# A change to a kernel

A Trainium2 kernel in Tile. Each change is traced through the code before it is run; then its result is given, and at the end why.

## The inputs

From the reference program:

~~~python
kernel_name = 'mk_conv_attn_hybrid_d2_conv_nchw256_c1d509'
~~~

The reference program's inputs, by name, type and shape:

~~~text
x: float32 [8, 256, 32, 32]
L0_conv_wq: float32 [4, 64, 64]
L0_conv_wk: float32 [4, 64, 64]
L0_conv_wv: float32 [4, 64, 64]
L0_conv_w_off_dw: float32 [64, 1, 6, 6]
L0_conv_b_off_dw: float32 [64]
L0_conv_w_off_pw: float32 [2, 64]
L0_conv_cpb_w1: float32 [64, 2]
L0_conv_cpb_b1: float32 [64]
L0_conv_cpb_w2: float32 [64, 64]
L0_conv_cpb_b2: float32 [64]
L0_conv_cpb_w3: float32 [1, 64]
L0_conv_cpb_b3: float32 [1]
L0_conv_w_out: float32 [256, 256]
L0_conv_b_out: float32 [256]
L1_attn_q_weight: float32 [256, 256]
L1_ffn_router_w: float32 [8, 256]
L1_ffn_w1: float32 [8, 256, 256]
L1_ffn_b1: float32 [8, 256]
L1_ffn_w2: float32 [8, 256, 256]
L1_ffn_b2: float32 [8, 256]
~~~

## The kernel

This version passes the check below.

~~~python
from contextlib import ExitStack
import numpy as np
import concourse.bass as bass
import concourse.tile as tile
from concourse import mybir
from concourse._compat import with_exitstack
F32 = mybir.dt.float32
I32 = mybir.dt.int32
AF = mybir.ActivationFunctionType
ALU = mybir.AluOpType
AX = mybir.AxisListType
PSUM = bass.MemoryType.PSUM
P = 128
C = 256
H = W = 32
N = H * W
NJ = 64
KS = 6
E = 8
Q = 256
EPS = 1e-5
SLOTS = 256
TILES = (2 * N + E * (SLOTS - 1)) // SLOTS
_PAR = [
    ("wq", 256), ("wk", 256), ("wv", 256), ("wo", 512), ("w2", 128), ("z3", 47),
    ("dw", 36), ("dwb", 1), ("pw", 4), ("w1x", 1), ("w1y", 1), ("cb1", 1), ("cb2", 1), ("cb3", 1),
    ("bo", 2), ("rw", 64),
]
_CST = [
    ("ident", 128), ("gavg", 128), ("base", 512), ("basef", 128),
    ("gq", 1), ("cx", 1), ("cy", 8), ("rev", 64), ("eps", 1),
    ("ones", 128), ("before", 128), ("full", 32), ("upto", 64), ("tiles", 8 * TILES),
]
def _columns(spec):
    at, out = 0, {}
    for name, n in spec:
        out[name] = slice(at, at + n)
        at += n
    return out, at
PAR, NPAR = _columns(_PAR)
CST, NCST = _columns(_CST)
STEPS = 128
TURNS = STEPS // 2
LAYER1 = 56
OFFSETS = 31
FILL = 2.8
def in_order(tc):
    last = {}
    for ins in tc.nc.cur_bb.bb.instructions:
        before = last.get(ins.engine)
        if before is not None:
            tc.add_manual_dep(
                ins, before.name,
                mybir.DependencyInfo(mybir.DependencyClass.NoSync, mybir.DependencyReason.DATA),
                reason="in order",
            )
        last[ins.engine] = ins
@with_exitstack
def tile_conv_attn_hybrid(ctx: ExitStack, tc: tile.TileContext, x, par, qw, w1, w2_, b2, cst, out):
    nc = tc.nc
    NB = x.shape[0]
    cpool = ctx.enter_context(tc.tile_pool(name="const", bufs=1))
    one = ctx.enter_context(tc.tile_pool(name="one", bufs=1))
    small = ctx.enter_context(tc.tile_pool(name="small", bufs=2))
    t8 = ctx.enter_context(tc.tile_pool(name="t8", bufs=7))
    t4 = ctx.enter_context(tc.tile_pool(name="t4", bufs=1))
    t2 = ctx.enter_context(tc.tile_pool(name="t2", bufs=11))
    hpool = ctx.enter_context(tc.tile_pool(name="h", bufs=1))
    wpool = ctx.enter_context(tc.tile_pool(name="w", bufs=3))
    abpool = ctx.enter_context(tc.tile_pool(name="ab", bufs=2))
    dram = ctx.enter_context(tc.tile_pool(name="dram", bufs=3, space=bass.MemoryType.DRAM))
    ps_s = ctx.enter_context(tc.tile_pool(name="ps_s", bufs=1, space=PSUM))
    ps_h = ctx.enter_context(tc.tile_pool(name="ps_h", bufs=2, space=PSUM))
    ps_a = ctx.enter_context(tc.tile_pool(name="ps_a", bufs=1, space=PSUM))
    ps_m = ctx.enter_context(tc.tile_pool(name="ps_m", bufs=2, space=PSUM))
    def big(name):
        return t8.tile([P, 2, N], F32, tag="t8", name=name)
    def mid(name, shape=(P, N)):
        return t4.tile(list(shape), F32, tag="t4", name=name)
    def low(name, shape=(P, 2, Q)):
        return t2.tile(list(shape), F32, tag="t2", name=name)
    def psum(name):
        return ps_m.tile([P, 512], F32, tag="ps", name=name)
    def tokens(name):
        return big(name).rearrange("p a (m d) -> p (a m) d", d=C)
    def acc(name):
        return ps_a.tile([P, 2, Q], F32, tag="acc", name=name)
    def xin(b):
        return x[b].rearrange("(k p) h w -> p k (h w)", p=P)
    xb0 = big("xb")
    nc.sync.dma_start(out=xb0, in_=xin(0))
    cs = cpool.tile([P, NCST], F32, name="cs")
    nc.scalar.dma_start(out=cs, in_=cst)
    pr_ = cpool.tile([P, NPAR], F32, name="pr_")
    nc.scalar.dma_start(out=pr_, in_=par)
    qwt = cpool.tile([P, 2, C], F32, name="qwt")
    nc.sync.dma_start(out=qwt, in_=qw.rearrange("(k p) e -> p k e", p=P))
    b2t = cpool.tile([E, C], F32, name="b2t")
    nc.sync.dma_start(out=b2t, in_=b2)
    def par_(name):
        return pr_[:, PAR[name]]
    def cst_(name):
        return cs[:, CST[name]]
    ident = cst_("ident")
    eps = cst_("eps")
    wq = par_("wq").rearrange("p (k o) -> p k o", k=2)
    wk = par_("wk").rearrange("p (k o) -> p k o", k=2)
    wv = par_("wv").rearrange("p (k o) -> p k o", k=2)
    wo = par_("wo").rearrange("p (k o) -> p k o", k=2)
    rw = par_("rw").rearrange("p (k e) -> p k e", k=2)
    base = cst_("base")
    rev = cst_("rev")
    pw = par_("pw")
    pwf = cpool.tile([P, 4, 32], F32, name="pwf")
    nc.vector.tensor_copy(pwf, pw.unsqueeze(2).to_broadcast([P, 4, 32]))
    frames = [cpool.tile([P, 2, H + 2, W + 2], F32, name=f"qp{n}") for n in range(2)]
    for qp in frames:
        nc.gpsimd.memset(qp, 0.0)
    kvd = cpool.tile([P, 2, P], F32, name="kvd")
    nc.gpsimd.memset(kvd, 0.0)
    def halves(h):
        return slice(h * 512, (h + 1) * 512)
    def quarter(q):
        return slice(q * Q, (q + 1) * Q)
    def run(steps):
        for _ in steps:
            pass
    xss = [nc.dram_tensor(f"xs{n}", [TILES * SLOTS, C], F32, kind="Internal").ap() for n in range(2)]
    zero = low("zero", (P, C))
    nc.vector.memset(zero, 0.0)
    run0, run1, run2 = (cpool.tile([P, 12, E], F32, name=f"run{n}") for n in range(3))
    for r in (run0, run1, run2):
        nc.vector.memset(r, 0.0)
    def prep(xb, qp, st):
        stats = small.tile([P, 2, 2, 6], F32, name="stats")
        mv = small.tile([P, 2, 2], F32, name="mv")
        for k in range(2):
            for h in range(2):
                nc.vector.bn_stats(stats[:, k, h, :], xb[:, k, halves(h)])
            nc.vector.bn_aggr(mv[:, k, :], stats[:, k, :, :].rearrange("p h s -> p (h s)"))
            yield 0
        gm = psum("gm")
        nc.tensor.matmul(gm[:, 0:2], lhsT=cst_("gavg"), rhs=mv[:, :, 0], start=True, stop=True)
        gmean = small.tile([P, 2], F32, name="gmean")
        nc.vector.tensor_copy(gmean, gm[:, 0:2])
        dm = small.tile([P, 2], F32, name="dm")
        nc.vector.tensor_sub(dm, mv[:, :, 0], gmean)
        nc.vector.tensor_mul(dm, dm, dm)
        nc.vector.tensor_add(dm, dm, mv[:, :, 1])
        yield 0.2
        gv = psum("gv")
        nc.tensor.matmul(gv[:, 0:2], lhsT=cst_("gavg"), rhs=dm, start=True, stop=True)
        grs = small.tile([P, 2], F32, name="grs")
        nc.scalar.activation(grs, gv[:, 0:2], AF.Sqrt, bias=eps)
        yield 0.2
        nc.vector.reciprocal(grs, grs)
        xn = xb
        for k in range(2):
            nc.vector.tensor_scalar(
                xn[:, k, :], xb[:, k, :], gmean[:, k : k + 1], grs[:, k : k + 1], ALU.subtract, ALU.mult
            )
            yield 0
        for k in range(2):
            for h in range(2):
                qs = psum("qs")
                nc.tensor.matmul(qs, lhsT=wq[:, k, :], rhs=xn[:, k, halves(h)], start=True, stop=True)
                nc.scalar.copy(
                    qp[:, k, 1 + 16 * h : 17 + 16 * h, 1 : W + 1], qs.rearrange("p (y x) -> p y x", x=W)
                )
            yield 1.7
        oc = one.tile([P, 2, 8, 8], F32, name="oc")
        dw = par_("dw")
        for t in range(KS * KS):
            ky, kx = divmod(t, KS)
            for k in range(2):
                tap = qp[:, k, ky : ky + 29 : 4, kx : kx + 29 : 4]
                if t == 0:
                    nc.vector.tensor_scalar(oc[:, k], tap, dw[:, 0:1], par_("dwb"), ALU.mult, ALU.add)
                else:
                    nc.vector.scalar_tensor_tensor(
                        oc[:, k], tap, dw[:, t : t + 1], oc[:, k], ALU.mult, ALU.add
                    )
            if t % 2:
                yield 0
        oa = one.tile([P, 2, NJ], F32, name="oa")
        nc.scalar.activation(oa, oc.rearrange("p k y x -> p k (y x)"), AF.Gelu)
        yield 0
        op = psum("op")
        for g in range(2):
            for c in range(2):
                nc.tensor.matmul(
                    op.rearrange("p (c k g j) -> p c k g j", c=2, k=2, g=2)[:, c, :, g, :],
                    lhsT=pw[:, 2 * g + c : 2 * g + c + 1].to_broadcast([P, P]), rhs=oa, start=True, stop=True,
                )
        gk = one.tile([P, 640], F32, name="gk")
        nc.scalar.activation(gk[:, 0:512], op, AF.Tanh)
        opf = psum("opf")
        nc.tensor.matmul(
            opf[:, 0:128].rearrange("p (k j) -> p k j", k=2),
            lhsT=pwf.rearrange("p a x -> p (a x)"), rhs=oa, start=True, stop=True,
        )
        nc.scalar.activation(gk[:, 512:640], opf[:, 0:128], AF.Tanh)
        yield 1.2
        nc.vector.scalar_tensor_tensor(gk[:, 0:512], gk[:, 0:512], 4.0, base, ALU.mult, ALU.add)
        nc.vector.scalar_tensor_tensor(gk[:, 512:640], gk[:, 512:640], 4.0, cst_("basef"), ALU.mult, ALU.add)
        nc.vector.tensor_scalar(gk, gk, 2.0 / 7.0, -1.0, ALU.mult, ALU.add)
        ft = one.tile([P, 2 * NJ], F32, name="ft")
        nc.vector.tensor_scalar(ft, gk[:, 512:640], -1.0, cst_("gq"), ALU.mult, ALU.add)
        fl = one.tile([P, 2 * NJ], F32, name="fl")
        nc.scalar.activation(fl, ft, AF.Abs)
        nc.scalar.activation(fl, fl, AF.Ln, bias=1.0)
        yield 0
        nc.vector.tensor_scalar(ft, ft, 0.0, 2.0, ALU.is_ge, ALU.mult)
        nc.vector.scalar_tensor_tensor(ft, ft, -1.0, fl, ALU.add, ALU.mult)
        yield 0
        fp = psum("fp")
        nc.tensor.transpose(fp[:, 0:128], ft, ident)
        fr = one.tile([P, 2, 64], F32, name="fr")
        fpv = fp[:, 0:128].rearrange("p (g c x) -> p c g x", g=2, c=2)
        nc.vector.tensor_copy(fr[:, 0].rearrange("p (g x) -> p g x", g=2), fpv[:, 0])
        nc.vector.tensor_copy(
            fr[:, 1].rearrange("p (h g y) -> p h g y", h=2, g=2),
            fpv[:, 1].rearrange("p g (h y) -> p h g y", h=2),
        )
        fd = dram.tile([2, NJ, P], F32, name="fd")
        nc.sync.dma_start(out=fd.rearrange("k j f -> (k j) f"), in_=fr.rearrange("p c f -> p (c f)"))
        st["fd"] = fd
        yield 0.2
        nc.vector.tensor_scalar(gk[:, 0:512], gk[:, 0:512], 1.0, 16.0, ALU.add, ALU.mult)
        hx = one.tile([P, 256], F32, name="hx")
        nc.scalar.activation(hx, gk[:, 0:256], AF.Abs, bias=cst_("cx"))
        nc.scalar.activation(hx, hx, AF.Relu, bias=1.0, scale=-1.0)
        yield 0
        wt = big("wt")
        wt = wt.rearrange("p a (t f) -> p (a t) f", f=256)
        cy = cst_("cy")
        for t in range(8):
            nc.scalar.activation(wt[:, t, :], gk[:, 256:512], AF.Abs, bias=cy[:, t : t + 1])
            if t % 2:
                w2_ = wt[:, t - 1 : t + 1, :]
                nc.scalar.activation(w2_, w2_, AF.Relu, bias=1.0, scale=-1.0)
                nc.gpsimd.tensor_tensor(w2_, w2_, hx.unsqueeze(1).to_broadcast([P, 2, 256]), ALU.mult)
                yield 0
        xt = big("xt")
        xt = xt.rearrange("p a (t k c) -> p (a t) k c", k=2, c=P)
        for u in range(4):
            tp = psum("tp")
            tpv = tp.rearrange("p (t k c) -> p t k c", k=2, c=P)
            for t in range(2):
                for k in range(2):
                    c0 = (2 * u + t) * P
                    nc.tensor.transpose(tpv[:, t, k, :], xn[:, k, c0 : c0 + P], ident)
            nc.vector.tensor_copy(xt[:, 2 * u : 2 * u + 2], tpv)
            yield 0.6
        kv = psum("kv")
        for k in range(2):
            for t in range(8):
                nc.tensor.matmul(
                    kv[:, k * P : (k + 1) * P], lhsT=xt[:, t, k, :], rhs=wt[:, t, k * P : (k + 1) * P],
                    start=(t == 0), stop=(t == 7),
                )
        for g in range(2):
            d = slice(g * 64, (g + 1) * 64)
            nc.vector.tensor_copy(
                kvd[d].rearrange("p k (q g m) -> p k q g m", q=4, g=2)[:, :, :, g, :],
                kv[d, 0:256].rearrange("p (k j) -> p k j", k=2)[:, :, d].rearrange("p k (m q) -> p k q m", q=4),
            )
        yield 3.8
        kp = psum("kp")
        for k in range(2):
            nc.tensor.matmul(kp[:, k * P : (k + 1) * P], lhsT=wk[:, k, :], rhs=kvd[:, k, :], start=True, stop=True)
        for k in range(2):
            nc.tensor.matmul(
                kp[:, (2 + k) * P : (3 + k) * P], lhsT=kvd[:, k, :], rhs=wv[:, k, :], start=True, stop=True
            )
        kd = small.tile([P, 2, P], F32, name="kd")
        nc.vector.tensor_scalar(kd, kp[:, 0:256].rearrange("p (k j) -> p k j", k=2), 0.125, None, ALU.mult)
        vt = small.tile([P, 2, P], F32, name="vt")
        nc.vector.tensor_copy(vt, kp[:, 256:512].rearrange("p (k j) -> p k j", k=2))
        st.update(kd=kd, vt=vt, qp=qp)
        yield 1
    def terms(st, k, h, part):
        fd = st["fd"].rearrange("k (s r) f -> k r s f", r=2)
        ta = abpool.tile([P, 16, 2, 32], F32, name="ta")
        tb = abpool.tile([P, 16, 2, 16], F32, name="tb")
        taf = ta.rearrange("p s g x -> p s (g x)")
        tbf = tb.rearrange("p s g y -> p s (g y)")
        ss = slice(part * 16, (part + 1) * 16)
        for r in range(2):
            rs = slice(64 * r, 64 * r + 64)
            nc.sync.dma_start(out=taf[rs], in_=fd[k, r, ss, 0:64].partition_broadcast(64))
            nc.sync.dma_start(out=tbf[rs], in_=fd[k, r, ss, 64 + 32 * h : 96 + 32 * h].partition_broadcast(64))
        def scale():
            nc.scalar.activation(taf, taf, AF.Identity, bias=par_("cb1"), scale=par_("w1x"))
            nc.vector.tensor_scalar(tbf, tbf, par_("w1y"), None, ALU.mult)
        return (ta, tb), scale
    def first_layer(terms_, n):
        ta, tb = terms_
        h1 = hpool.tile([P, 2, 16, W], F32, name="h1", bufs=4)
        nc.gpsimd.tensor_tensor(
            h1,
            ta[:, n].unsqueeze(2).to_broadcast([P, 2, 16, W]),
            tb[:, n].unsqueeze(3).to_broadcast([P, 2, 16, W]),
            ALU.add,
        )
        nc.scalar.activation(h1, h1, AF.Relu)
        return h1
    def second_layer(h1):
        h2p = ps_h.tile([P, 2, 512], F32, tag="h2p", name="h2p")
        for r, g in ((0, 0), (1, 1), (0, 1), (1, 0)):
            rs, gs = slice(64 * r, 64 * r + 64), slice(64 * g, 64 * g + 64)
            nc.tensor.matmul(
                h2p[gs, r, :], lhsT=par_("w2")[rs, gs], rhs=h1[rs, g].rearrange("p y x -> p (y x)"),
                start=True, stop=True, tile_position=(64 * r, 64 * g),
            )
        h2 = hpool.tile([P, 2, 512], F32, name="h2", bufs=8)
        nc.vector.tensor_scalar(h2, h2p, par_("cb2"), 0.0, ALU.add, ALU.max)
        return h2
    def third_layer(st, k, h, part, h2s):
        if part == 0:
            st["sim"] = ps_s.tile([P, 512], F32, tag="sim", name="sim")
            nc.tensor.matmul(
                st["sim"].rearrange("p (y x) -> p y x", x=W),
                lhsT=st["kd"][:, k, :],
                rhs=st["qp"][:, k, 1 + 16 * h : 17 + 16 * h, 1 : W + 1],
                start=True, stop=False,
            )
        sim = st["sim"]
        for u in range(2):
            m = 2 * part + u
            for q in range(4):
                nc.tensor.matmul(
                    sim[32 * q : 32 * q + 32, :], lhsT=par_("z3")[:, 15 - m : 47 - m],
                    rhs=h2s[2 * u + q // 2][:, q % 2, :],
                    start=False, stop=(m == 15), tile_position=(0, 32 * q),
                )
        if part < 7:
            return None
        ss = low("ss", (P, 512))
        nc.scalar.activation(ss, sim, AF.Identity, bias=par_("cb3"))
        return ss
    def softmax(st, k, h, ss, o):
        ex = low("ex", (P, 4, 128))
        def each_head(src, op, name):
            part = small.tile([P, 32], F32, name=name + "p")
            nc.vector.tensor_reduce(part, src.rearrange("p c (j m) -> p (c j) m", m=16), AX.X, op)
            head = small.tile([P, 8], F32, name=name)
            nc.vector.tensor_reduce(
                head.rearrange("p (c g) -> p c g", g=2),
                part.rearrange("p (c q g) -> p c g q", q=4, g=2), AX.X, op,
            )
            return head
        def combine(src, head, op):
            for c in range(4):
                nc.vector.tensor_tensor(
                    ex[:, c].rearrange("p (q g m) -> p q g m", q=4, g=2),
                    src[:, c].rearrange("p (q g m) -> p q g m", q=4, g=2),
                    head[:, 2 * c : 2 * c + 2].unsqueeze(1).unsqueeze(3).to_broadcast([P, 4, 2, 16]), op,
                )
        def turn(src, name):
            tp = psum(name)
            for i in range(4):
                nc.tensor.transpose(tp[:, i * P : (i + 1) * P], src[:, i * P : (i + 1) * P], ident)
            return tp
        lt = turn(ss, "lt").rearrange("p (c j) -> p c j", j=128)
        combine(lt, each_head(lt, ALU.max, "mx"), ALU.subtract)
        nc.scalar.activation(ex, ex, AF.Exp)
        yield 0.6
        sm = each_head(ex, ALU.add, "sm")
        nc.vector.reciprocal(sm, sm)
        combine(ex, sm, ALU.mult)
        yield 0
        at = low("at", (P, 512))
        nc.scalar.copy(at, turn(ex.rearrange("p c j -> p (c j)"), "at_"))
        yield 0.6
        ov = psum("ov")
        nc.tensor.matmul(ov, lhsT=st["vt"][:, k, :], rhs=at, start=True, stop=True)
        nc.vector.tensor_copy(o[:, k, halves(h)], ov)
        yield 0.85
    def statistics(src, mv, pair):
        for m in (2 * pair, 2 * pair + 1):
            s6 = small.tile([P, 6], F32, name="ls6")
            nc.vector.bn_stats(s6, src[:, m, :])
            nc.vector.bn_aggr(mv[:, m, :], s6)
    def normalize(src, dst, mv):
        rs = small.tile([P, 8], F32, name="lrs")
        nc.scalar.activation(rs, mv[:, :, 1], AF.Sqrt, bias=eps)
        yield 0
        nc.vector.reciprocal(rs, rs)
        sh = small.tile([P, 8], F32, name="lsh")
        nc.vector.scalar_tensor_tensor(sh, mv[:, :, 0], -1.0, rs, ALU.mult, ALU.mult)
        for m in range(8):
            nc.scalar.activation(
                dst[:, m, :], src[:, m, :], AF.Identity, bias=sh[:, m : m + 1], scale=rs[:, m : m + 1]
            )
            if m % 4 == 3:
                yield 0
        return rs, sh
    def by_channels(src, dst):
        for h in range(2):
            for k in range(2):
                tp = psum("bp")
                for m in range(4):
                    nc.tensor.transpose(
                        tp[:, m * P : (m + 1) * P], src[:, 4 * h + m, k * P : (k + 1) * P], ident
                    )
                nc.scalar.copy(dst[:, k, halves(h)], tp)
            yield 1.2
    def attention(b, st, last, o, rt):
        x = big("x")
        nc.sync.dma_start(out=x, in_=xin(b))
        for k in range(2):
            nc.scalar.activation(x[:, k, :], x[:, k, :], AF.Identity, bias=par_("bo")[:, k : k + 1])
        yield from softmax(st, 1, 1, last, o)
        x1 = tokens("x1")
        mv = small.tile([P, 8, 2], F32, name="lmv")
        for pair in range(5):
            if pair < 4:
                wp = psum("wp").rearrange("p (u c) -> p u c", u=2)
                for u in range(2):
                    ts = slice((2 * pair + u) * P, (2 * pair + u + 1) * P)
                    for k in range(2):
                        nc.tensor.matmul(
                            wp[:, u, :], lhsT=o[:, k, ts], rhs=wo[:, k, :],
                            start=(u == 0 and k == 0), stop=False, skip_group_check=True,
                        )
                    for k in range(2):
                        nc.tensor.matmul(
                            wp[:, u, k * P : (k + 1) * P], lhsT=x[:, k, ts], rhs=ident,
                            start=False, stop=True, skip_group_check=True,
                        )
                nc.scalar.copy(x1[:, 2 * pair : 2 * pair + 2, :], wp)
            if pair:
                statistics(x1, mv, pair - 1)
            yield 2.6 if pair < 4 else 0
        tt = tokens("tt")
        yield from normalize(x1, tt, mv)
        tn = big("tn")
        yield from by_channels(tt, tn)
        qt = big("qt")
        for h in range(2):
            for e in range(2):
                qs = psum("q1")
                for k in range(2):
                    nc.tensor.matmul(
                        qs, lhsT=qwt[:, k, e * P : (e + 1) * P], rhs=tn[:, k, halves(h)],
                        start=(k == 0), stop=(k == 1),
                    )
                nc.scalar.copy(qt[:, e, halves(h)], qs)
                yield 1.7
        mv = small.tile([P, 8, 2], F32, name="lmv")
        sg = None
        for n in range(18):
            if n < 16:
                q, mp = divmod(n, 4)
                ap = psum("ap").rearrange("p (u i) -> p u i", u=2)
                for u in range(2):
                    m0 = (2 * mp + u) * P
                    for k in range(2):
                        nc.tensor.matmul(
                            ap[:, u, :], lhsT=tn[:, k, m0 : m0 + P], rhs=qt[:, k, quarter(q)],
                            start=(k == 0), stop=(k == 1),
                        )
                sg_, sg = sg, low("sg")
                nc.scalar.activation(sg, ap, AF.Sigmoid)
            else:
                sg_, sg = sg, None
            if n % 4 == 1 and n > 1:
                statistics(x1, mv, n // 4 - 1)
            if sg_ is not None:
                q, mp = divmod(n - 1, 4)
                if mp == 0:
                    vp = acc("vp")
                for u in range(2):
                    m = 2 * mp + u
                    for i in range(2):
                        nc.tensor.matmul(
                            vp[:, i, :], lhsT=sg_[:, u, i * P : (i + 1) * P], rhs=tt[:, m, :],
                            start=(m == 0 and i == 0), stop=(m == 7), skip_group_check=True,
                        )
                if mp == 3:
                    xs = x1[:, 2 * q : 2 * q + 2, :]
                    nc.vector.tensor_tensor(xs, xs, vp, ALU.add)
            yield 1.7 * (n < 16) + 1.7 * (0 < n < 17)
        ut = tokens("ut")
        rs, sh = yield from normalize(x1, ut, mv)
        un = big("un")
        yield from by_channels(ut, un)
        nc.vector.tensor_scalar(rs, rs, 1.0, None, ALU.add)
        for m in range(8):
            nc.scalar.activation(
                x1[:, m, :], x1[:, m, :], AF.Identity, bias=sh[:, m : m + 1], scale=rs[:, m : m + 1]
            )
            if m == 3:
                yield 0
        yield from route(un, rt)
        ct = rt.pop("ct")
        xu = dram.tile([N, C], F32, name="xu")
        xuv = xu.rearrange("(m p) c -> p m c", p=P)
        for pair in range(4):
            yp = psum("yp").rearrange("p (u c) -> p u c", u=2)
            for u in range(2):
                m = 2 * pair + u
                nc.tensor.matmul(
                    yp[:, u, :], lhsT=ct[:, m * P : (m + 1) * P], rhs=b2t,
                    start=(u == 0), stop=True, skip_group_check=True,
                )
            xs = x1[:, 2 * pair : 2 * pair + 2, :]
            nc.vector.tensor_tensor(xs, xs, yp, ALU.add)
            nc.sync.dma_start(out=xuv[:, 2 * pair : 2 * pair + 2, :], in_=xs)
            if pair % 2:
                yield 1.7
        xs, group = xss[b % 2], f"slots{b}"
        for m in range(8):
            for c in range(2):
                col = 8 * c + m
                sent = nc.gpsimd.indirect_dma_start(
                    out=xs[:, :], out_offset=bass.IndirectOffsetOnAxis(ap=rt["slot"][:, col : col + 1], axis=0),
                    in_=ut[:, m, :], in_offset=None,
                )
                if m or c:
                    tc.declare_no_dep(sent.ins, group=group, reason="other slots")
                tc.add_to_no_dep_group(group, sent.ins)
            if m % 2:
                yield 0
        rt.update(xs=xs, xu=xu)
    def route(un, rt):
        def t(name, shape=(P, 8, E)):
            return one.tile(list(shape), F32, name=name)
        def s(name):
            return one.tile([P, 8], F32, name=name)
        def wide(a):
            return a.unsqueeze(2).to_broadcast([P, 8, E])
        def held(name, shape, dtype=F32):
            return small.tile(list(shape), dtype, name=name, bufs=3)
        revv = rev.rearrange("p (m e) -> p m e", e=E)
        lq = psum("lq")
        for k in range(2):
            for q in range(4):
                nc.tensor.matmul(
                    lq[32 * q : 32 * q + 32, 0:Q], lhsT=rw[:, k, :], rhs=un[:, k, quarter(q)],
                    start=(k == 0), stop=(k == 1), tile_position=(0, 32 * q),
                )
        lqs = low("lqs", (P, Q))
        nc.scalar.copy(lqs, lq[:, 0:Q])
        yield 1
        lp = psum("lp")
        for c in range(2):
            nc.tensor.transpose(lp[:, c * P : (c + 1) * P], lqs[:, c * P : (c + 1) * P], ident)
        pb = t("pb")
        nc.vector.tensor_copy(
            pb.rearrange("p (q c) e -> p q c e", c=2),
            lp[:, 0:Q].rearrange("p (c q e) -> p q c e", c=2, q=4)[:, :, :, 0:E],
        )
        m0 = s("m0")
        nc.vector.tensor_reduce(m0, pb, AX.X, ALU.max)
        nc.vector.tensor_tensor(pb, pb, wide(m0), ALU.subtract)
        nc.scalar.activation(pb, pb, AF.Exp)
        yield 0.3
        def pick(name):
            m = held("m" + name, (P, 8))
            nc.vector.tensor_reduce(m, pb, AX.X, ALU.max)
            oh = t("oh" + name)
            nc.vector.tensor_tensor(oh, pb, wide(m), ALU.is_equal)
            nc.vector.tensor_tensor(oh, oh, revv, ALU.mult)
            first = s("f" + name)
            nc.vector.tensor_reduce(first, oh, AX.X, ALU.max)
            nc.vector.tensor_tensor(oh, revv, wide(first), ALU.is_equal)
            return m, oh
        nc.vector.tensor_reduce(m0, pb, AX.X, ALU.add)
        nc.vector.reciprocal(m0, m0)
        nc.vector.tensor_tensor(pb, pb, wide(m0), ALU.mult)
        m1, oh1 = pick("1")
        yield 0
        nc.vector.scalar_tensor_tensor(pb, oh1, -2.0, pb, ALU.mult, ALU.add)
        m2, oh2 = pick("2")
        nc.vector.tensor_tensor(run0[:, 4:12], oh1, oh2, ALU.add)
        yield 0
        inc = t("inc")
        nc.vector.tensor_tensor(run1[:, 4:12], run0[:, 4:12], run0[:, 3:11], ALU.add)
        nc.vector.tensor_tensor(run2[:, 4:12], run1[:, 4:12], run1[:, 2:10], ALU.add)
        nc.vector.tensor_tensor(inc, run2[:, 4:12], run2[:, 0:8], ALU.add)
        den = s("den")
        nc.vector.tensor_tensor(den, m1, m2, ALU.add)
        nc.vector.tensor_scalar(den, den, 1e-12, None, ALU.max)
        nc.vector.reciprocal(den, den)
        nc.vector.tensor_tensor(m1, m1, den, ALU.mult)
        nc.vector.tensor_tensor(m2, m2, den, ALU.mult)
        yield 0
        cnt = psum("cnt")
        cv = cnt[:, 0:64].rearrange("p (m e) -> p m e", e=E)
        nc.tensor.matmul(cv, lhsT=cst_("before"), rhs=run0[:, 4:12], start=True, stop=False, skip_group_check=True)
        nc.tensor.matmul(cv, lhsT=cst_("ones"), rhs=inc, start=False, stop=True, skip_group_check=True)
        nc.tensor.matmul(cnt[:, 64:72], lhsT=cst_("ones"), rhs=inc[:, 7, :], start=False, stop=True, skip_group_check=True)
        before = t("before")
        nc.vector.tensor_copy(before, cv)
        need = t("need", (P, E, 4))
        nc.vector.tensor_tensor(
            need, cnt[:, 64:72].unsqueeze(2).to_broadcast([P, E, 4]),
            cst_("full").rearrange("p (e n) -> p e n", n=4), ALU.is_gt,
        )
        need_ = s("need_")
        nc.vector.tensor_reduce(need_, need, AX.X, ALU.add)
        upto = t("upto")
        nc.vector.tensor_tensor(
            upto, need_.unsqueeze(1).to_broadcast([P, E, E]), cst_("upto").rearrange("p (e f) -> p e f", f=E), ALU.mult
        )
        end = s("end")
        nc.vector.tensor_reduce(end, upto, AX.X, ALU.add)
        yield 0.8
        cw = t("cw")
        nc.vector.tensor_tensor(cw, oh1, wide(m1), ALU.mult)
        cw2 = t("cw2")
        nc.vector.tensor_tensor(cw2, oh2, wide(m2), ALU.mult)
        nc.vector.tensor_tensor(cw, cw, cw2, ALU.add)
        base = s("base")
        nc.vector.tensor_tensor(base, end, need_, ALU.subtract)
        at = t("place")
        nc.vector.scalar_tensor_tensor(
            at, base.unsqueeze(1).to_broadcast([P, 8, E]), float(SLOTS), before, ALU.mult, ALU.add
        )
        place = t("place_", (P, 16))
        for c, oh in enumerate((oh1, oh2)):
            nc.vector.tensor_tensor(oh, oh, at, ALU.mult)
            nc.vector.tensor_reduce(place[:, 8 * c : 8 * c + 8], oh, AX.X, ALU.add)
        slot = held("slot", (P, 16), I32)
        nc.vector.tensor_copy(slot, place)
        yield 0
        which = t("which", (P, TILES, E))
        nc.vector.tensor_tensor(
            which, end.unsqueeze(1).to_broadcast([P, TILES, E]),
            cst_("tiles").rearrange("p (t e) -> p t e", e=E), ALU.is_le,
        )
        expert = t("expert", (P, TILES))
        nc.vector.tensor_reduce(expert, which, AX.X, ALU.add)
        nc.vector.tensor_scalar(expert, expert, float(E - 1), None, ALU.min)
        expert_ = held("expert_", (P, TILES), I32)
        nc.vector.tensor_copy(expert_, expert)
        ct = t4.tile([E, N], F32, tag="t4", name="ct")
        for h in range(2):
            cp = psum("cp")
            for m in range(4):
                nc.tensor.transpose(cp[0:E, m * P : (m + 1) * P], cw[:, 4 * h + m, :], ident)
            nc.vector.tensor_copy(ct[:, halves(h)], cp[0:E, :])
        yield 1
        rt.update(ct=ct, slot=slot, expert=expert_, w=(m1, m2))
    PAUSE = None
    def experts(b, rt):
        xs, xu, slot = rt["xs"], rt["xu"], rt["slot"]
        yv = dram.tile([TILES * SLOTS, C], F32, name="ys")
        tiles = {}
        def fetch(t):
            e = nc.sync.value_load(rt["expert"][0:1, t : t + 1], min_val=0, max_val=E - 1)
            f1 = wpool.tile([P, 2 * C + 2], F32, name="w1")
            nc.sync.dma_start(out=f1, in_=w1[bass.ds(e, 1)].rearrange("e p c -> (e p) c"))
            xl = low("xl")
            nc.sync.dma_start(out=xl, in_=xs[t * SLOTS : (t + 1) * SLOTS, :].rearrange("(s p) c -> p s c", p=P))
            f2 = wpool.tile([P, 2 * C], F32, name="w2")
            nc.sync.dma_start(out=f2, in_=w2_[bass.ds(e, 1)].rearrange("e p c -> (e p) c"))
            tiles[t] = [f1, f2, xl]
        yield PAUSE
        yield PAUSE
        fetch(0)
        yield PAUSE
        for n in range(TILES + 2):
            if n >= 2:
                _, f2, ht = tiles.pop(n - 2)
                yp = psum("yp").rearrange("p (s c) -> p s c", s=2)
                for s in range(2):
                    for f in range(2):
                        nc.tensor.matmul(
                            yp[:, s, :], lhsT=ht[:, f, s * P : (s + 1) * P], rhs=f2[:, f * C : (f + 1) * C],
                            start=(f == 0), stop=(f == 1),
                        )
                yt = low("yt")
                nc.vector.tensor_copy(yt, yp)
                nc.sync.dma_start(
                    out=yv[(n - 2) * SLOTS : (n - 1) * SLOTS, :].rearrange("(s p) c -> p s c", p=P), in_=yt
                )
                yield 1.7
            if n + 1 < TILES:
                fetch(n + 1)
            if 1 <= n <= TILES:
                f1, _, xg = tiles[n - 1]
                hp = psum("hp").rearrange("p (f i) -> p f i", f=2)
                for f in range(2):
                    for k in range(2):
                        nc.tensor.matmul(
                            hp[:, f, :], lhsT=f1[:, k * C + f * P : k * C + (f + 1) * P], rhs=xg[:, k, :],
                            start=(k == 0), stop=(k == 1),
                        )
                ht = low("ht")
                for f in range(2):
                    nc.scalar.activation(ht[:, f, :], hp[:, f, :], AF.Gelu, bias=f1[:, 2 * C + f : 2 * C + f + 1])
                tiles[n - 1][2] = ht
                yield 1.7
            if n < TILES:
                xl = tiles[n][2]
                tp = psum("tp").rearrange("p (k i) -> p k i", k=2)
                for k in range(2):
                    for s in range(2):
                        nc.tensor.transpose(tp[:, k, s * P : (s + 1) * P], xl[:, s, k * P : (k + 1) * P], ident)
                xg = low("xg")
                nc.scalar.copy(xg, tp)
                tiles[n][2] = xg
                yield 0.6
                if n < TILES - 1:
                    yield PAUSE
        yield PAUSE
        yield PAUSE
        yield PAUSE
        got, sums = {}, {}
        for n in range(6):
            if n >= 2:
                xl = sums.pop(n - 2)
                tp = psum("op").rearrange("p (k i) -> p k i", k=2)
                for k in range(2):
                    for u in range(2):
                        nc.tensor.transpose(tp[:, k, u * P : (u + 1) * P], xl[:, u, k * P : (k + 1) * P], ident)
                ot = low("ot")
                nc.scalar.copy(ot, tp)
                nc.sync.dma_start(
                    out=out[b].rearrange("(k p) h w -> p k (h w)", p=P)[:, :, quarter(n - 2)], in_=ot
                )
                yield 0.6
            if 1 <= n <= 4:
                xl, gs = got.pop(n - 1)
                for c in range(2):
                    for u in range(2):
                        m = 2 * (n - 1) + u
                        nc.vector.scalar_tensor_tensor(
                            xl[:, u, :], gs[c][:, u, :], rt["w"][c][:, m : m + 1], xl[:, u, :], ALU.mult, ALU.add
                        )
                sums[n - 1] = xl
            if n < 4:
                xl = low("xc")
                nc.sync.dma_start(out=xl, in_=xu.rearrange("(m p) c -> p m c", p=P)[:, 2 * n : 2 * n + 2, :])
                gs = [low(f"g{c}") for c in range(2)]
                for u in range(2):
                    for c in range(2):
                        col = 8 * c + 2 * n + u
                        nc.gpsimd.indirect_dma_start(
                            out=gs[c][:, u, :], out_offset=None, in_=yv[:, :],
                            in_offset=bass.IndirectOffsetOnAxis(ap=slot[:, col : col + 1], axis=0),
                        )
                got[n] = xl, gs
            if n < 5:
                yield PAUSE
    class Side:
        def __init__(self, prep_steps):
            self.prep, self.taken, self.waiting, self.left = prep_steps, 0, [], True
        def step(self, due):
            while self.waiting:
                w = next(self.waiting[0], None)
                if w is not None:
                    return w
                self.waiting.pop(0)
            if self.left and self.taken < due:
                w = next(self.prep, None)
                self.taken += 1
                self.left = w is not None
                return w or 0
            return 0
        def finish(self):
            while self.left or self.waiting:
                self.step(1 << 30)
    sts, os_ = [{} for _ in range(NB)], {}
    run(prep(xb0, frames[0], sts[0]))
    total = NB * STEPS
    table, scale = terms(sts[0], 0, 0, 0)
    scale()
    h1s = [first_layer(table, n) for n in range(2)]
    h2s, side = [], None
    main, taken, mixtures = iter(()), 0, []
    def place(t):
        b, s = divmod(t, STEPS)
        return b, s // 64, s // 32 % 2
    def routed(b, st, ss, o):
        rt = {}
        yield from attention(b, st, ss, o, rt)
        mixtures.append(experts(b, rt))
    def logits(t):
        nonlocal main, taken
        b, k, h = place(t)
        ss = third_layer(sts[b], k, h, t // 4 % 8, h2s[:4])
        del h2s[:4]
        if ss is None:
            return None
        if (k, h) == (0, 0):
            os_[b] = big("o")
        if (k, h) == (1, 1):
            main, taken = routed(b, sts[b], ss, os_.pop(b)), 0
        else:
            return softmax(sts[b], k, h, ss, os_[b])
    def mix(most):
        spent = 0
        while mixtures and spent < most:
            w = next(mixtures[0], "end")
            if w == "end":
                mixtures.pop(0)
            elif w is PAUSE:
                break
            else:
                spent += w
        return spent
    for n in range(NB * TURNS):
        b, i = divmod(n, TURNS)
        if i == 0:
            steps = iter(())
            if b + 1 < NB:
                xb = big("xb")
                nc.sync.dma_start(out=xb, in_=xin(b + 1))
                steps = prep(xb, frames[(b + 1) % 2], sts[b + 1])
            side = Side(steps)
        if b == 0 and i in (8, 16):
            nc.sync.dma_start(
                out=xss[i // 8 - 1].rearrange("(t p) c -> p t c", p=P),
                in_=zero.unsqueeze(1).to_broadcast([P, TILES * SLOTS // P, C]),
            )
        ahead = (n // 8 + 1) * 16
        if ahead < total:
            if n % 8 == 3:
                b_, k_, h_ = place(ahead)
                coming, scale = terms(sts[b_], k_, h_, ahead // 16 % 2)
            elif n % 8 == 5:
                scale()
            elif n % 8 == 7:
                table = coming
        h1s_ = h1s
        if n + 1 < NB * TURNS:
            h1s = [first_layer(table, (2 * n + 2 + r) % 16) for r in range(2)]
        h2s += [second_layer(h1) for h1 in h1s_]
        ready = n % 2 == 0 and n and logits(2 * n - 1)
        spent = 0
        while taken < (i + 1) * LAYER1 // TURNS:
            spent += next(main, 0)
            taken += 1
        spent += side.step(OFFSETS * (i + 1) // 40 if i < 44 else OFFSETS + (i - 43))
        if ready:
            side.waiting.append(ready)
        mix(FILL - spent)
        if i == TURNS - 1:
            side.finish()
            run(main)
    logits(total - 1)
    for _ in main:
        mix(1.7)
    while mixtures:
        mix(4.0)
    in_order(tc)
def _blocks(mats):
    a = np.zeros((P, len(mats) // 2, P), np.float32)
    for n, m in enumerate(mats):
        k, g = divmod(n, 2)
        a[g * 64 : (g + 1) * 64, k, g * 64 : (g + 1) * 64] = m
    return a.reshape(P, -1)
def _params(i):
    def twice(a):
        a = np.asarray(a).reshape(64, -1)
        return np.concatenate([a, a], 0)
    wide = np.zeros((P, 47), np.float32)
    pw = np.zeros((P, 2, 2), np.float32)
    for g in range(2):
        wide[g * 64 : (g + 1) * 64, 15 + 16 * g] = i["L0_conv_cpb_w3"][0]
        pw[g * 64 : (g + 1) * 64, g, :] = i["L0_conv_w_off_pw"].T
    w2 = i["L0_conv_cpb_w2"].T
    router = np.zeros((C, 32), np.float32)
    router[:, :E] = i["L1_ffn_router_w"].T
    cols = {
        "wq": _blocks([m.T for m in i["L0_conv_wq"]]),
        "wk": _blocks([m.T for m in i["L0_conv_wk"]]),
        "wv": _blocks([m.T for m in i["L0_conv_wv"]]),
        "wo": i["L0_conv_w_out"].T.reshape(2, P, C).transpose(1, 0, 2).reshape(P, 2 * C),
        "w2": _blocks([w2, w2]),
        "z3": wide,
        "dw": twice(i["L0_conv_w_off_dw"]),
        "dwb": twice(i["L0_conv_b_off_dw"]),
        "pw": pw.reshape(P, 4),
        "w1x": twice(i["L0_conv_cpb_w1"][:, 0]),
        "w1y": twice(i["L0_conv_cpb_w1"][:, 1]),
        "cb1": twice(i["L0_conv_cpb_b1"]),
        "cb2": twice(i["L0_conv_cpb_b2"]),
        "cb3": np.broadcast_to(i["L0_conv_cpb_b3"].reshape(1, 1), (P, 1)),
        "bo": i["L0_conv_b_out"].reshape(2, P).T,
        "rw": router.reshape(2, P, 32).transpose(1, 0, 2).reshape(P, 64),
    }
    return np.concatenate([cols[n] for n, _ in _PAR], 1)
def _constants():
    p = np.arange(P)
    j = np.arange(NJ)
    grid = np.stack([j % 8, j // 8])
    cols = {
        "ident": np.eye(P),
        "gavg": (p[:, None] // 8 == p[None, :] // 8) / 8.0,
        "base": np.broadcast_to(np.repeat(grid[:, None, :], 4, 1).reshape(1, 512), (P, 512)),
        "basef": np.tile(grid[(p // 32) % 2], (1, 2)),
        "gq": (2.0 * (p % 32) / 31.0 - 1.0)[:, None],
        "cx": (-0.5 - p % 32)[:, None],
        "cy": -0.5 - (4 * np.arange(8)[None, :] + p[:, None] // 32),
        "rev": np.broadcast_to(np.tile(E - np.arange(E), 8)[None, :], (P, 64)),
        "eps": np.full((P, 1), EPS),
        "ones": np.ones((P, P)),
        "before": (p[:, None] < p[None, :]) - 1.0,
        "full": np.broadcast_to(np.tile(SLOTS * np.arange(4), E)[None, :], (P, 32)),
        "upto": np.broadcast_to((np.arange(E)[None, :] <= np.arange(E)[:, None]).reshape(1, 64), (P, 64)),
        "tiles": np.broadcast_to(np.repeat(np.arange(TILES), E)[None, :], (P, 8 * TILES)),
    }
    return np.concatenate([cols[n].astype(np.float32) for n, _ in _CST], 1)
def arrays_of(inputs):
    i = {k: np.asarray(v) for k, v in inputs.items()}
    def rows(a):
        return a.reshape(E, 2, P, C).transpose(0, 2, 1, 3).reshape(E, P, 2 * C)
    b1 = i["L1_ffn_b1"].reshape(E, 2, P).transpose(0, 2, 1)
    return {
        "in_x": i["x"], "in_par": _params(i), "in_qw": i["L1_attn_q_weight"],
        "in_w1": np.concatenate([rows(i["L1_ffn_w1"]), b1], 2), "in_w2": rows(i["L1_ffn_w2"]),
        "in_b2": i["L1_ffn_b2"], "in_cst": _constants(),
    }
def kernel(**inputs):
    import concourse.bacc as bacc
    from concourse.bass_utils import run_bass_kernel_spmd
    arrays = {k: np.ascontiguousarray(v) for k, v in arrays_of(inputs).items()}
    nc = bacc.Bacc("TRN2", target_bir_lowering=False, num_devices=1)
    args = [
        nc.dram_tensor(name, a.shape, mybir.dt.from_np(a.dtype), kind="ExternalInput").ap()
        for name, a in arrays.items()
    ]
    out = nc.dram_tensor("out_x", arrays["in_x"].shape, F32, kind="ExternalOutput").ap()
    with tile.TileContext(nc) as tc:
        tile_conv_attn_hybrid(tc, *args, out)
    r = run_bass_kernel_spmd(nc, [arrays], core_ids=[0])
    return r.results[0]["out_x"]
~~~

## The check

Each version is built for the chip and then run in the instruction-level simulator with its race detector on. The run must end, and the outputs must be finite and agree with the reference within bounds. A version can fail by a data race, a semaphore race, a deadlock, NaN or inf, wrong values, a read of memory that it has not written, or a refusal by the build. The simulator fills memory that was never written with NaN and refuses most reads of bytes that still belong to an earlier tile. Tile gives a tile its slot at its first write; tiles of one tag take their slots in the order in which the code first writes them, while other ready work may be reordered; a deadlock over slots is found when the kernel is built.

## Change 1, to the kernel above

~~~diff
--- before.py
+++ after.py
@@ -42,7 +42,7 @@
 STEPS = 128
 TURNS = STEPS // 2
 LAYER1 = 56
-OFFSETS = 31
+OFFSETS = 32
 FILL = 2.8
 def in_order(tc):
     last = {}
@@ -118,6 +118,23 @@
         nc.gpsimd.memset(qp, 0.0)
     kvd = cpool.tile([P, 2, P], F32, name="kvd")
     nc.gpsimd.memset(kvd, 0.0)
+    ncb2 = cpool.tile([P, 1], F32, name="ncb2")
+    nc.vector.tensor_scalar(ncb2, par_("cb2"), -1.0, None, ALU.mult)
+    lin = cpool.tile([P, 2], F32, name="lin")
+    lin_ = cpool.tile([P, 2], F32, name="lin_")
+    lp = psum("lin")
+    nc.tensor.matmul(lp[:, 0:1], lhsT=par_("w2"), rhs=par_("w1y"), start=True, stop=True)
+    nc.vector.tensor_copy(lin_[:, 0:1], lp[:, 0:1])
+    nc.vector.tensor_copy(lin_[:, 1:2], par_("cb2"))
+    lp = psum("lin")
+    nc.tensor.matmul(
+        lp[:, 0:2], lhsT=par_("z3")[:, 15:16].to_broadcast([P, P]), rhs=lin_, start=True, stop=True
+    )
+    even, odd = slice(0, 64), slice(64, 128)
+    nc.vector.memset(lin[even, 0:1], 0.0)
+    nc.vector.tensor_copy(lin[even, 1:2], par_("cb3")[even])
+    nc.vector.tensor_copy(lin[odd, 0:1], lp[odd, 0:1])
+    nc.vector.tensor_tensor(lin[odd, 1:2], lp[odd, 1:2], par_("cb3")[odd], ALU.add)
     def halves(h):
         return slice(h * 512, (h + 1) * 512)
     def quarter(q):
@@ -225,7 +242,20 @@
         fd = dram.tile([2, NJ, P], F32, name="fd")
         nc.sync.dma_start(out=fd.rearrange("k j f -> (k j) f"), in_=fr.rearrange("p c f -> p (c f)"))
         st["fd"] = fd
+        c3 = small.tile([P, 2, 2, 16], F32, name="c3")
+        fdv = fd.rearrange("k (m q) (x h g y) -> q g m k h x y", q=4, x=2, h=2, g=2)
+        for q in range(4):
+            for g in range(2):
+                r0 = 32 * q + 16 * g
+                for k in range(2):
+                    nc.sync.dma_start(out=c3[r0 : r0 + 16, k], in_=fdv[q, g, :, k, :, 1, :])
+        st["c3"] = c3
         yield 0.2
+        yield 0
+        nc.vector.tensor_scalar(
+            c3.rearrange("p k h y -> p (k h y)"), c3.rearrange("p k h y -> p (k h y)"),
+            lin[:, 0:1], lin[:, 1:2], ALU.mult, ALU.add,
+        )
         nc.vector.tensor_scalar(gk[:, 0:512], gk[:, 0:512], 1.0, 16.0, ALU.add, ALU.mult)
         hx = one.tile([P, 256], F32, name="hx")
         nc.scalar.activation(hx, gk[:, 0:256], AF.Abs, bias=cst_("cx"))
@@ -282,30 +312,43 @@
     def terms(st, k, h, part):
         fd = st["fd"].rearrange("k (s r) f -> k r s f", r=2)
         ta = abpool.tile([P, 16, 2, 32], F32, name="ta")
-        tb = abpool.tile([P, 16, 2, 16], F32, name="tb")
+        nb = abpool.tile([P, 16, 2, 16], F32, name="nb")
+        nc_ = abpool.tile([P, 2, 8, 16], F32, name="nc")
         taf = ta.rearrange("p s g x -> p s (g x)")
-        tbf = tb.rearrange("p s g y -> p s (g y)")
+        nbf = nb.rearrange("p s g y -> p s (g y)")
         ss = slice(part * 16, (part + 1) * 16)
         for r in range(2):
             rs = slice(64 * r, 64 * r + 64)
             nc.sync.dma_start(out=taf[rs], in_=fd[k, r, ss, 0:64].partition_broadcast(64))
-            nc.sync.dma_start(out=tbf[rs], in_=fd[k, r, ss, 64 + 32 * h : 96 + 32 * h].partition_broadcast(64))
+            nc.sync.dma_start(out=nbf[rs], in_=fd[k, r, ss, 64 + 32 * h : 96 + 32 * h].partition_broadcast(64))
         def scale():
             nc.scalar.activation(taf, taf, AF.Identity, bias=par_("cb1"), scale=par_("w1x"))
-            nc.vector.tensor_scalar(tbf, tbf, par_("w1y"), None, ALU.mult)
-        return (ta, tb), scale
+            nc.vector.tensor_scalar(nbf, nbf, par_("w1y"), -1.0, ALU.mult, ALU.mult)
+        def second():
+            cps = [psum("cp") for _ in range(2)]
+            for r, g in ((0, 0), (1, 1), (0, 1), (1, 0)):
+                rs, gs = slice(64 * r, 64 * r + 64), slice(64 * g, 64 * g + 64)
+                nc.tensor.matmul(
+                    cps[r][gs, 0:P], lhsT=par_("w2")[rs, gs], rhs=nb[rs, 1::2, g, :],
+                    start=True, stop=True, tile_position=(64 * r, 64 * g),
+                )
+            for r in range(2):
+                nc.scalar.activation(
+                    nc_[:, r].rearrange("p s y -> p (s y)"), cps[r][:, 0:P], AF.Identity, bias=ncb2
+                )
+        return (ta, nb, nc_), scale, second
     def first_layer(terms_, n):
-        ta, tb = terms_
+        ta, nb, _ = terms_
         h1 = hpool.tile([P, 2, 16, W], F32, name="h1", bufs=4)
-        nc.gpsimd.tensor_tensor(
-            h1,
-            ta[:, n].unsqueeze(2).to_broadcast([P, 2, 16, W]),
-            tb[:, n].unsqueeze(3).to_broadcast([P, 2, 16, W]),
-            ALU.add,
-        )
+        a = ta[:, n].unsqueeze(2).to_broadcast([P, 2, 16, W])
+        b = nb[:, n].unsqueeze(3).to_broadcast([P, 2, 16, W])
+        if n % 2:
+            nc.vector.tensor_tensor(h1, a, b, ALU.max)
+            return h1, terms_[2][:, :, n // 2]
+        nc.gpsimd.tensor_tensor(h1, a, b, ALU.subtract)
         nc.scalar.activation(h1, h1, AF.Relu)
-        return h1
-    def second_layer(h1):
+        return h1, None
+    def second_layer(h1, nc_):
         h2p = ps_h.tile([P, 2, 512], F32, tag="h2p", name="h2p")
         for r, g in ((0, 0), (1, 1), (0, 1), (1, 0)):
             rs, gs = slice(64 * r, 64 * r + 64), slice(64 * g, 64 * g + 64)
@@ -314,7 +357,13 @@
                 start=True, stop=True, tile_position=(64 * r, 64 * g),
             )
         h2 = hpool.tile([P, 2, 512], F32, name="h2", bufs=8)
-        nc.vector.tensor_scalar(h2, h2p, par_("cb2"), 0.0, ALU.add, ALU.max)
+        if nc_ is None:
+            nc.scalar.activation(h2, h2p, AF.Relu, bias=par_("cb2"))
+            return h2
+        nc.vector.tensor_tensor(
+            h2.rearrange("p r (y x) -> p r y x", x=W), h2p.rearrange("p r (y x) -> p r y x", x=W),
+            nc_.unsqueeze(3).to_broadcast([P, 2, 16, W]), ALU.max,
+        )
         return h2
     def third_layer(st, k, h, part, h2s):
         if part == 0:
@@ -337,7 +386,10 @@
         if part < 7:
             return None
         ss = low("ss", (P, 512))
-        nc.scalar.activation(ss, sim, AF.Identity, bias=par_("cb3"))
+        nc.vector.tensor_tensor(
+            ss.rearrange("p (y x) -> p y x", x=W), sim.rearrange("p (y x) -> p y x", x=W),
+            st["c3"][:, k, h, :].unsqueeze(2).to_broadcast([P, 16, W]), ALU.add,
+        )
         return ss
     def softmax(st, k, h, ss, o):
         ex = low("ex", (P, 4, 128))
@@ -767,8 +819,9 @@
     sts, os_ = [{} for _ in range(NB)], {}
     run(prep(xb0, frames[0], sts[0]))
     total = NB * STEPS
-    table, scale = terms(sts[0], 0, 0, 0)
+    table, scale, second = terms(sts[0], 0, 0, 0)
     scale()
+    second()
     h1s = [first_layer(table, n) for n in range(2)]
     h2s, side = [], None
     main, taken, mixtures = iter(()), 0, []
@@ -821,15 +874,17 @@
         if ahead < total:
             if n % 8 == 3:
                 b_, k_, h_ = place(ahead)
-                coming, scale = terms(sts[b_], k_, h_, ahead // 16 % 2)
+                coming, scale, second = terms(sts[b_], k_, h_, ahead // 16 % 2)
             elif n % 8 == 5:
                 scale()
+            elif n % 8 == 6:
+                second()
             elif n % 8 == 7:
                 table = coming
         h1s_ = h1s
         if n + 1 < NB * TURNS:
             h1s = [first_layer(table, (2 * n + 2 + r) % 16) for r in range(2)]
-        h2s += [second_layer(h1) for h1 in h1s_]
+        h2s += [second_layer(*h1) for h1 in h1s_]
         ready = n % 2 == 0 and n and logits(2 * n - 1)
         spent = 0
         while taken < (i + 1) * LAYER1 // TURNS:
~~~

### Trace

1. Hunks in order.
 - `OFFSETS` goes from 31 to 32, which alters side pacing.
 - Setup adds const tiles `ncb2`, `lin`, `lin_` and two `ps` PSUM tiles named "lin".
 - `prep` adds `c3` (pool `small`, [P,2,2,16]), 16 DMAs from `fd`, one yield and one scaling.
 - `terms` renames `tb` to `nb`, negates its scale, and adds tile `nc` and `second()`, which takes two `ps` tiles.
 - `first_layer` moves odd n to VectorE with `max`; even n subtracts on GpSimd.
 - `second_layer` takes `nc_`: even uses ScalarE Relu, odd uses VectorE max.
 - `third_layer` adds `c3` in place of `cb3`.
 - The main loop calls `second()` at `n % 8 == 6`.

2. Is the algebra right for odd n? `nb` = -w1y·y, so the old h1 is relu(a - nb) = max(a, nb) - nb. The old h2 is relu(W2·max - W2·nb + cb2). With nc = W2·nb - cb2, which is what `bias=ncb2` gives, this equals max(W2·max, nc) - nc. The new h2 is therefore too large by nc, and the logits must gain -W3·nc, which for r = g is W3·cb2 + (W3·W2·w1y)·y. For even n, subtracting `nb` then Relu, then Relu with `cb2`, is the old form.

3. Does `lin` hold those two numbers? `lhsT=par_("w2")` is block-diagonal w2.T, so lp[:,0] = W2·w1y in both halves. `lin_` = [W2·w1y, cb2]. Column 15 of `z3` is w3 on partitions 0-63 and zero on 64-127 (the g=1 copy sits in column 31). The broadcast lhsT gives every output row one sum over 64 channels, with no double count. Odd rows get [slope, const + cb3]; even rows get [0, cb3]. Every byte of `lin` is written. `lin[odd,1:2]` has one PSUM and one SBUF input, both starting at partition 64, so neither the one-PSUM-input rule nor the quadrant rule is touched.

4. Are the odd steps really on partitions 64-127 of `sim`? The logits use `h2s[2 * u + q // 2]`; four h2 tiles belong to one part, so step t = 4·part + 2u + q//2 and its parity is q//2. q = 2, 3 write rows 64-127 through `sim[32 * q : 32 * q + 32, :]`. The parity passed to `first_layer` is `(2n+2+r) % 16`, hence r; the initial call uses n = 0, 1. Parities agree.

5. Does `c3` use the same row order? `z3[:, 15 - m : 47 - m]` puts w3 for g in column m + 16g, so the row is 32q + 16g + m. j = 2s + r = 8·part + 4u + 2(q//2) + q%2 = 4m + q. `c3` writes `r0 = 32*q + 16*g`, with m as the partition and the source split `(m q)`. Row format in `fd`: f = 64x + 32h + 16g + y, where x=1 is the y-coordinate half; `fr[:, 1]` is laid out "h g y" and the old `terms` slice `64 + 32 * h` agrees. Source and destination are both [16,2,16]. The 8 (q,g) pairs cover all 128 rows for both k.

6. Who orders `c3`? The `fd` write, the DMAs and the `tensor_scalar` all touch tracked tiles. DMA order on a queue is not completion, but the tile dependency supplies the wait. The partition is dim 0 of each destination. `c3` has two slots, one per image; image b's last read is at turn 0 of image b+1, and the third image's write comes about 30 prep steps later. No slot cycle results.

7. Does pacing still deliver `fd`? Yields before it: 2+1+1+2+2+18 = 26, then 27 to 30, and the `fd` yield is 31. For i = 39, due = 32·40//40 = 32. `terms` for the next image is called at i = 59, where due is 48; softmax steps delay a few turns only. The total prep is about 42 yields, and `side.finish()` closes any rest at i = 63.

8. Can `second()` deadlock on `ps_m`, which has two slots? It holds both until the two activations. Is any other `ps` tile alive across a yield? `ap`, `wp`, `lt`, `at_`, `ov`, `cnt`, `kp`, `hp` and `yp` are all last read before their yield. Program order per engine (`in_order`) is then consistent: four matmuls, two ScalarE reads. Row tile 0 writes only `cps[0]` and row tile 1 only `cps[1]`, so the bank rule for different row tiles holds.

9. Indices of `nc_`: `nb[rs, 1::2, g, :]` gives odd s as s' = n//2; the output is at partitions g, tile r. `second_layer` puts (g, channel) on partitions and r in the free dim, reading `terms_[2][:, :, n // 2]` of shape [P,2,16]. These match. Lifetimes: loaded at n%8=3, scaled at 5, `second` at 6, first used at 7. The previous table's `nc_` is read last at n%8=7 and is overwritten only at the following group's successor. Two slots suffice.

10. Is the matmul with out `[64, 128]` and rhs `[64, 8, 16]` accepted? The element counts agree at 128 and order is row-major on both sides. Other calls match ranks by rearranging the output or the rhs; the builder's check is not printed, so this stays a residual risk.

11. Operand legality: `nc.vector.tensor_tensor(h1, a, b, ALU.max)` reads two SBUF tiles from partition 0. The h2 max and the `ss` add each have one PSUM input, fp32. Patterns have at most three free dims, as `combine` uses on VectorE.

12. Space, in bytes per partition, rounded to 32.
 - const: 5792+6272+2048+1024+512+18496+1024+1152 = 36320.
 - `one`: 9408.
 - `small`: 5504 + 576 = 6080.
 - t8: 57344; t4: 4096; t2: 22528.
 - h: 16384+32768 = 49152.
 - w: (2080+2048)·3 = 12384; ab: 12288.
 - Sum 209600. Added: nc 2048, c3 512, three small const tiles 96 = 2656. New sum 212256.
 The Trainium skill's page on SBUF gives 224 - 16 = 208 KiB, or 212992. It fits with 736 bytes left; a handful of builder constants should still fit.

13. PSUM: sim 1 bank, h2p 2·2, acc 1, ps 2 = 8 banks, unchanged, since the new tiles share tag "ps".

14. Weighing: the algebra for r = g, row order, slots and lifetimes close. Remaining risks are the rank mismatch in step 10 and the thin space margin in step 12, both build refusals. The riskiest new access is the read of `c3` by the `ss` add, closed by the row match `r0 = 32 * q + 16 * g` and the scaling in `prep` before `kd` is formed. A pass is forecast.

Verdict before the run: it passes the check (chance of passing: 84 in 100).

### Result

The version passed the check. It also gave the right result on a Trainium2 chip.

## Why change 1 passed

A near version failed with a data race:

~~~text
PsumBankConflict: PSUM bank conflict (core 0): PE WRITE(t2_374) and the earlier PE WRITE(t2_374) both use PSUM bank 7, partitions 64-95, and nothing orders them: the earlier instruction is PE instruction #52 and engine PE is only synchronized with PE instructions through #50. PSUM collision: two Tensor Engine matmuls from different row tiles (stationary operands at SBUF partitions 64 and 0, tiling mode 64x64) write the same PSUM bank quadrant (partitions 64-127 and 64-127) without ordering. The PE array runs different row tiles of one tiling mode concurrently; on trn2 this is NRT error 1004 (PSUM_COLLISION) at 4 or more fp32 columns per matmul and silently wrong sums at 1-2 columns.
[cut]
~~~

From that version to this one:

~~~diff
--- before.py
+++ after.py
@@ -326,12 +326,15 @@
             nc.vector.tensor_scalar(nbf, nbf, par_("w1y"), -1.0, ALU.mult, ALU.mult)
         def second():
-            tp = psum("t2")
+            cps = [psum("cp") for _ in range(2)]
             for r, g in ((0, 0), (1, 1), (0, 1), (1, 0)):
                 rs, gs = slice(64 * r, 64 * r + 64), slice(64 * g, 64 * g + 64)
                 nc.tensor.matmul(
-                    tp[gs, P * r : P * r + P], lhsT=par_("w2")[rs, gs], rhs=nb[rs, 1::2, g, :],
+                    cps[r][gs, 0:P], lhsT=par_("w2")[rs, gs], rhs=nb[rs, 1::2, g, :],
                     start=True, stop=True, tile_position=(64 * r, 64 * g),
                 )
-            nc.scalar.activation(nc_.rearrange("p r s y -> p (r s y)"), tp[:, 0:Q], AF.Identity, bias=ncb2)
+            for r in range(2):
+                nc.scalar.activation(
+                    nc_[:, r].rearrange("p s y -> p (s y)"), cps[r][:, 0:P], AF.Identity, bias=ncb2
+                )
         return (ta, nb, nc_), scale, second
     def first_layer(terms_, n):
~~~

The riskiest place is `second()`. Its four matmuls form two row tiles, r = 0 and r = 1, and each row tile writes both partition halves through `gs`. The near version put both in one tile: `tp[gs, P * r : P * r + P]`. The two r ranges start 512 bytes apart, so both lie in one 2 KiB bank. The message reports two PE writes to bank 7, partitions 64-127, with stationary operands at partitions 64 and 0. Likely these are (1, 1) and (0, 1), the only two groups with that output half.

The deciding rule is in the message and the Trainium skill's page on PSUM: different row tiles of one tiling mode may not write one bank and quadrant unordered, and disjoint columns do not help. Tile leaves two TensorE instructions in queue order only. The message gives error 1004 at 4 or more columns; here there are 128.

`cps = [psum("cp") for _ in range(2)]` with `cps[r][gs, 0:P]` gives each row tile its own bank. The remaining same-bank pairs share a row tile and differ in `gs`. Both `ps_m` slots are held only until the two `nc.scalar.activation` reads. Where r = g the bias algebra also holds: there, on rows 64-79 and 112-127, `c3` restores what `max` leaves out.

The trace in hindsight. The forecast was right. Step 8 decided it: row tile 0 writes only `cps[0]` and row tile 1 only `cps[1]`, and both slots are released before any yield. Steps 2 to 5 close the algebra for r = g and the row order j = 4m + q.

Step 7 is false in one count: "The total prep is about 42 yields"; the code gives 43 (31 up to the `fd` yield, then 1, 1, 4, 4, 1, 1). Nothing depended on it.

The pass settles step 10, where the unprinted builder check left the [64, 8, 16] operand open, and step 12, where "a handful of builder constants should still fit" was a guess. The sums 209600, 2656, 212256 and the 736 bytes left recount correctly.

To carry over. When a change adds matmuls with `tile_position` in more than one row tile, check that no two row tiles of one tiling mode write the same PSUM bank and quadrant unordered, even in disjoint columns, and that the extra PSUM tiles still fit the pool's slots.
